# A change to a kernel

A Trainium2 kernel in Tile for eight cores. Each change is traced through the code before it is run; then its result is given, and at the end why.

## The inputs

From the reference program:

~~~python
kernel_name = 'mk_adaln_d1_jaxref_r4_fd6cbe'
~~~

The reference program's inputs, by name, type and shape, before any split over the cores:

~~~text
L0_attn_x: bfloat16 [2, 2048, 256]
L0_attn_Wq: bfloat16 [256, 256]
L0_attn_bq: bfloat16 [256]
L0_attn_Wk: bfloat16 [256, 256]
L0_attn_bk: bfloat16 [256]
L0_attn_Wv: bfloat16 [256, 256]
L0_attn_bv: bfloat16 [256]
L0_attn_Wo: bfloat16 [256, 256]
L0_attn_bo: bfloat16 [256]
L0_ffn_w_g: bfloat16 [256, 8]
L0_ffn_c_fc: bfloat16 [8, 256, 1024]
L0_ffn_c_proj: bfloat16 [8, 1024, 256]
L0_c: bfloat16 [2, 256]
L0_wmod: bfloat16 [256, 1536]
~~~

## The kernel

This version passes the check below.

~~~python
import numpy as np
import concourse.bass as bass
import concourse.tile as tile
from concourse import mybir
ACT = mybir.ActivationFunctionType
ALU = mybir.AluOpType
F32 = mybir.dt.float32
F16 = mybir.dt.float16
BF16 = mybir.dt.bfloat16
I32 = mybir.dt.int32
I16 = mybir.dt.int16
U32 = mybir.dt.uint32
GROUPS = [list(range(8))]
NQ = 512
CAP = 1280
NC16 = 784 + 256 + 256 + 2
KV = 2048 + 4 * 272
SC = float(np.sqrt(0.25 * 128.0 / np.log(2.0)))
EXPS = float(np.log(2.0) / 128.0)
DVE_EVERY = 9
LAG = 8
FINV = 5
GAP = 4
STEPS = 6
NWARM = 18
def input_shard_spec():
    return {
        "L0_attn_x": ("core_a", ("core_b", "hbm"), None),
        "L0_c": ("core_a", None),
    }
def _consts():
    pos = np.arange(2048, dtype=np.float32)
    inv = (1.0 / 10000.0 ** (np.arange(8, dtype=np.float32) / np.float32(8))).astype(np.float32)
    ang = pos[None, :] * inv[:, None]
    sin, cos = np.sin(ang).astype(np.float32) * SC, np.cos(ang).astype(np.float32) * SC
    tab = np.zeros((4, 128, 2, 512), np.float16)
    c16 = np.tile(cos, (16, 1))
    s16 = np.tile(sin, (16, 1))
    for q in range(4):
        tab[q, :, 0] = c16[:, 512 * q : 512 * q + 512]
        tab[q, :, 1] = s16[:, 512 * q : 512 * q + 512]
    c = np.zeros((128, NC16), np.float16)
    c[:, 0:128] = np.eye(128)
    c[:, 128:256] = np.triu(np.ones((128, 128)))
    for par in range(2):
        for h in range(4):
            for d in range(16):
                c[64 * par + 16 * h + d, 256 + 128 * par + 32 * h + d] = 1.0
                c[64 * par + 16 * h + d, 784 + 128 * par + 32 * h + (d + 8) % 16] = 1.0 if d < 8 else -1.0
            c[4 * par + h, 512 + 128 * par + 32 * h + 16] = 1.0
    for p in range(128):
        c[p, 768 + p // 16] = 1.0
    c[:, 776:784] = np.arange(8)
    c[:, 1040:1296] = np.arange(1, 257)
    c[:, 1296] = np.arange(1, 129)
    c[:, 1297] = np.arange(129, 257)
    f = np.zeros((128, 2), np.float32)
    f[16::32, 0] = -8.0
    f[:, 1] = 1e-5
    before = np.zeros((8, 128, 8), np.float32)
    for r in range(8):
        before[r, :, :r] = 1.0
    return tab, c, f, before
def kernel(tc: tile.TileContext, ins: dict, outs: list) -> None:
    nc = tc.nc
    x_d = ins["L0_attn_x"]
    out_d = outs[0]
    tab_np, c16_np, cf_np, bef_np = _consts()
    tab_d = nc.inline_tensor(tab_np, name="ropetab")
    c16_d = nc.inline_tensor(c16_np, name="consts16")
    cf_d = nc.inline_tensor(cf_np, name="constsf")
    bef_d = nc.inline_tensor(bef_np, name="before")
    pid = nc.sync.partition_id()
    with (
        tc.sbuf_pool(name="const", bufs=1) as cp,
        tc.sbuf_pool(name="work", bufs=2) as wp,
        tc.sbuf_pool(name="pt", bufs=11) as ptp,
        tc.sbuf_pool(name="ep", bufs=2) as ep,
        tc.psum_pool(name="sps", bufs=3) as sps,
        tc.psum_pool(name="acc", bufs=2) as accp,
    ):
        def ps_tile(name):
            return sps.tile([128, 1024], F32, name=name, tag="s")
        def ac_tile(name, dt=F32):
            return accp.tile([128, 512] if dt == F32 else [128, 1024], dt, name=name, tag="acc")
        x_sb = cp.tile([128, 4, 256], BF16, name="x_sb")
        nc.sync.dma_start(x_sb[:], x_d.rearrange("a (i p) d -> p (a i) d", p=128))
        rows = cp.tile([1, 5, 256], BF16, name="rows")
        nc.scalar.dma_start(rows[:, 0, :], ins["L0_c"][:, :])
        wmod = cp.tile([128, 2, 1536], BF16, name="wmod", tag="wmod")
        wmod_v = ins["L0_wmod"].rearrange("(k p) n -> p k n", p=128)
        nc.scalar.dma_start(wmod[:, :, 0:512], wmod_v[:, :, 0:512])
        c16 = cp.tile([128, NC16], F16, name="c16")
        nc.scalar.dma_start(c16[:], c16_d[:, :])
        ident = c16[:, 0:128]
        tri = c16[:, 128:256]
        sel = [c16[:, 256:384], c16[:, 384:512]]
        selr = [c16[:, 784:912], c16[:, 912:1040]]
        selm = [c16[0:8, 512:640], c16[0:8, 640:768]]
        hmask = c16[:, 768:776]
        iota8 = c16[:, 776:784]
        iota = c16[:, 1040:1296]
        tokid = c16[:, 1296:1298]
        W = {n: cp.tile([128, 2, 256], BF16, name="w" + n) for n in "kqvo"}
        def wload(eng, n):
            eng.dma_start(W[n][:], ins["L0_attn_W" + n].rearrange("(k p) n -> p k n", p=128))
        wload(nc.sync, "k")
        for i, n in ((0, "k"), (1, "q"), (2, "v"), (3, "o")):
            nc.gpsimd.dma_start(rows[:, 1 + i, :], ins["L0_attn_b" + n][:].unsqueeze(0))
        tabs = cp.tile([128, 2, NQ], F16, name="tabs", tag="tabs")
        nc.sync.dma_start(tabs[:], tab_d[bass.ds(pid % 4, 1), :, :, :].rearrange("a p t n -> p (a t) n"))
        wload(nc.sync, "q")
        cf = cp.tile([128, 2], F32, name="cf")
        nc.gpsimd.dma_start(cf[:], cf_d[:, :])
        wload(nc.sync, "v")
        nc.gpsimd.dma_start(wmod[:, :, 512:1536], wmod_v[:, :, 512:1536])
        wload(nc.gpsimd, "o")
        bef = cp.tile([128, 8], F32, name="bef")
        nc.sync.dma_start(bef[:], bef_d[bass.ds(pid, 1), :, :].rearrange("a p e -> p (a e)"))
        wg = cp.tile([128, 2, 8], BF16, name="wg")
        nc.gpsimd.dma_start(wg[:], ins["L0_ffn_w_g"].rearrange("(k p) e -> p k e", p=128))
        kb = cf[:, 0:1]
        one1 = cp.tile([1, 1], BF16, name="one1")
        nc.vector.memset(one1[:], 1.0)
        ones = cp.tile([128, 128], F16, name="ones")
        nc.vector.memset(ones[:], 1.0)
        ones1 = cp.tile([1, 128], BF16, name="ones1")
        nc.vector.memset(ones1[:], 1.0)
        warm = cp.tile([128, 512], F16, name="warm", tag="warm")
        nc.vector.memset(warm[:], 0.0)
        wps0 = sps.tile([128, 1024], F32, name="wps0", tag="s")
        def warm_up(n):
            for _ in range(n):
                nc.tensor.matmul(wps0[:, 0:512], warm[:, 0:128], warm[:], start=True, stop=True)
        warm_up(NWARM)
        epst = cp.tile([128, 2], F32, name="epst")
        nc.vector.memset(epst[:], 1e-5)
        epsb = epst[:, 0:1]
        nc.scalar.activation(epst[:, 1:2], epsb, ACT.Sqrt)
        mine = cp.tile([128, KV], F16, name="mine")
        mine_k = mine[:, 0:2048].rearrange("p (g n) -> p g n", g=4)
        mine_v = mine[:, 2048:KV].rearrange("p (k h c) -> p k h c", k=4, h=16)
        nc.gpsimd.memset(mine[:, 2048:KV], 1.0)
        every = cp.tile([128, 8, KV], F16, name="every", tag="xch")
        kvall = cp.tile([128, 3, KV], F16, name="kvall", tag="kh")
        qS = cp.tile([128, 4, 512], F16, name="qS", tag="qS")
        cps = ac_tile("cps")
        for g in range(2):
            nc.tensor.matmul(cps[:, g : g + 1], rows[:, 0, 128 * g : 128 * g + 128], one1[:], start=True, stop=True)
        ccol = cp.tile([128, 2], F32, name="ccol")
        nc.vector.tensor_copy(ccol[:], cps[:, 0:2])
        th = cp.tile([128, 2], F32, name="th")
        nc.scalar.activation(th[:], ccol[:], ACT.Tanh, scale=0.5)
        hc = cp.tile([128, 2], F32, name="hc")
        nc.vector.tensor_scalar(hc[:], th[:], 0.5, 0.5, op0=ALU.mult, op1=ALU.add)
        silu = cp.tile([128, 2], F16, name="silu")
        nc.vector.tensor_tensor(silu[:], hc[:], ccol[:], op=ALU.mult)
        mps = ac_tile("mps")
        def modcol(dst, chunk):
            for g in range(2):
                for k in range(2):
                    nc.tensor.matmul(
                        dst[:, g : g + 1],
                        wmod[:, k, 256 * chunk + 128 * g : 256 * chunk + 128 * g + 128],
                        silu[:, k : k + 1],
                        start=k == 0, stop=k == 1,
                    )
        modcol(mps[:, 0:2], 0)
        modcol(mps[:, 2:4], 1)
        mcol = cp.tile([128, 4], F32, name="mcol")
        nc.vector.tensor_copy(mcol[:, 0:2], mps[:, 0:2])
        nc.vector.tensor_scalar(mcol[:, 2:4], mps[:, 2:4], 1.0, None, op0=ALU.add)
        bps = ac_tile("bps")
        for r in range(3):
            for g in range(2):
                nc.tensor.matmul(bps[:, 2 * r + g : 2 * r + g + 1], rows[:, 1 + r, 128 * g : 128 * g + 128], one1[:], start=True, stop=True)
        bcol = cp.tile([128, 6], F32, name="bcol")
        nc.vector.tensor_copy(bcol[:], bps[:, 0:6])
        def run(gen):
            for _ in gen:
                pass
        def rsqrt(dst, var, n, nm):
            v = cp.tile([128, n], F32, name="rv" + nm)
            a = cp.tile([128, n], F32, name="ra" + nm)
            hi = cp.tile([128, n], I32, name="rh" + nm)
            y = cp.tile([128, n], I32, name="ry" + nm)
            u = cp.tile([128, n], F32, name="ru" + nm)
            nc.vector.tensor_scalar(v[:], var, 1e-5, None, op0=ALU.add)
            yield "d"
            nc.vector.tensor_scalar(hi[:], v[:].bitcast(I32), 1, None, op0=ALU.arith_shift_right)
            yield "d"
            nc.vector.tensor_scalar(a[:], v[:], -0.5, None, op0=ALU.mult)
            nc.vector.tensor_scalar(y[:], hi[:], -1.0, float(0x5F3759DF), op0=ALU.mult, op1=ALU.add)
            cur = y[:].bitcast(F32)
            for it in range(2):
                yield "d"
                nc.vector.tensor_tensor(u[:], cur, cur, op=ALU.mult)
                yield "d"
                nc.vector.tensor_tensor(u[:], u[:], a[:], op=ALU.mult)
                yield "d"
                nxt = dst if it == 1 else cur
                nc.vector.scalar_tensor_tensor(nxt, u[:], 1.5, cur, op0=ALU.add, op1=ALU.mult)
            yield "d"
        def layernorm_T(src_f, n, hT, sh, sc, nm, newton):
            mv = cp.tile([128, n, 2], F32, name="mv" + nm)
            for i in range(n):
                st = wp.tile([128, 6], F32, name="st")
                nc.vector.bn_stats(st[:], src_f(i))
                yield "d"
                nc.vector.bn_aggr(mv[:, i, :], st[:])
            rs = cp.tile([128, n], F32, name="rs" + nm)
            yield "d"
            if newton:
                yield from rsqrt(rs[:], mv[:, :, 1], n, nm)
            else:
                sd = cp.tile([128, n], F32, name="sd" + nm)
                nc.scalar.activation(sd[:], mv[:, :, 1], ACT.Sqrt, bias=epsb)
                nc.vector.reciprocal(rs[:], sd[:])
            xn = (ptp if n == 4 else wp).tile([128, n, 256], F16, name="xn" + nm, tag="pt" if n == 4 else "xn")
            if n == 2:
                xnt[int(nm[1])] = xn
            for i in range(n):
                yield "d"
                nc.vector.tensor_scalar(xn[:, i, :], src_f(i), mv[:, i, 0:1], rs[:, i : i + 1], op0=ALU.subtract, op1=ALU.mult)
            yield "p"
            tp = ac_tile("tp" + nm, F16)
            tpv = tp[:, 0 : 256 * n].rearrange("p (g n) -> p g n", g=2)
            for i in range(n):
                for g in range(2):
                    nc.tensor.transpose(tpv[:, g, 128 * i : 128 * i + 128], xn[:, i, 128 * g : 128 * g + 128], ident)
            yield "e"
            nc.vector.tensor_scalar(hT[:, 0, :], tpv[:, 0, :], sc[:, 0:1], sh[:, 0:1], op0=ALU.mult, op1=ALU.add)
            nc.scalar.activation(hT[:, 1, :], tpv[:, 1, :], ACT.Identity, bias=sh[:, 1:2], scale=sc[:, 1:2])
        hT = cp.tile([128, 2, 512], F16, name="hT", tag="hT")
        run(layernorm_T(lambda i: x_sb[:, i, :], 4, hT, mcol[:, 0:2], mcol[:, 2:4], "1", False))
        warm_up(8)
        def project(n, G, ps):
            for k in range(2):
                nc.tensor.matmul(ps, W[n][:, k, 128 * G : 128 * G + 128], hT[:, k, :], start=k == 0, stop=k == 1)
        def rope_spread(ps, ev, sp, extra):
            tt = ptp.tile([128, 2, 512], F16, name="tt", tag="pt")
            for a in range(2):
                nc.vector.tensor_tensor(tt[:, a, :], ev[:], tabs[:, a, :], op=ALU.mult)
            for par in range(2):
                o = sp[:, 512 * par : 512 * par + 512]
                nc.tensor.matmul(o, sel[par], tt[:, 0, :], start=True, stop=False)
                nc.tensor.matmul(o, selr[par], tt[:, 1, :], start=False, stop=extra is None)
                if extra is not None:
                    nc.tensor.matmul(o, selm[par], extra, start=False, stop=True)
        ksum = cp.tile([128, 2], F32, name="ksum")
        km = cp.tile([128, 2, 8], F16, name="km")
        kqev = cp.tile([128, 4, 512], F16, name="kqev", tag="kq")
        kev, qev = kqev[:, 0:2, :], kqev[:, 2:4, :]
        kps = ps_tile("kps")
        for G in range(2):
            project("k", G, kps[:, 512 * G : 512 * G + 512])
        qps = ps_tile("qps")
        for G in range(2):
            project("q", G, qps[:, 512 * G : 512 * G + 512])
        def do_k(G):
            nc.scalar.activation(kev[:, G, :], kps[:, 512 * G : 512 * G + 512], ACT.Identity, bias=bcol[:, G : G + 1])
            junk = wp.tile([128, 128], F16, name="junk")
            nc.scalar.activation(junk[:], kev[:, G, 0:512:4], ACT.Abs, accum_out=ksum[:, G : G + 1])
            nc.vector.tensor_scalar(km[:, G, :], hmask, ksum[:, G : G + 1], 1.0 / 128.0, op0=ALU.mult, op1=ALU.mult)
            sp = ps_tile("ksp")
            rope_spread(None, kev[:, G, :], sp, None)
            nc.scalar.activation(mine[:, 1024 * G : 1024 * G + 1024], sp[:], ACT.Identity, bias=kb)
        def do_q(G):
            nc.scalar.activation(qev[:, G, :], qps[:, 512 * G : 512 * G + 512], ACT.Identity, bias=bcol[:, 2 + G : 3 + G])
            aq = wp.tile([128, 512], F16, name="aq", tag="jk")
            nc.vector.tensor_scalar(aq[:].bitcast(I16), qev[:, G, :].bitcast(I16), 0x7FFF, None, op0=ALU.bitwise_and)
            mp = ac_tile("mp")
            nc.tensor.matmul(mp[0:8, :], km[:, G, :], aq[:], start=True, stop=True)
            mrow = wp.tile([8, 512], F16, name="mrow")
            nc.vector.tensor_scalar(mrow[:], mp[0:8, :], 1.42 * SC * SC / 8.0, None, op0=ALU.mult)
            sp = ps_tile("qsp")
            rope_spread(None, qev[:, G, :], sp, mrow[:])
            nc.vector.tensor_copy(qS[:, 2 * G : 2 * G + 2, :].rearrange("p a n -> p (a n)"), sp[:])
        do_k(0)
        do_q(0)
        do_k(1)
        vps = ps_tile("vps")
        for t in range(4):
            for k in range(2):
                nc.tensor.matmul(vps[:, 256 * t : 256 * t + 256], hT[:, k, 128 * t : 128 * t + 128], W["v"][:, k, :], start=k == 0, stop=k == 1)
        nc.scalar.copy(mine_v[:, :, :, 0:16], vps[:].rearrange("p (k h c) -> p k h c", k=4, h=16))
        with tc.collective(replica_groups=GROUPS, shared_outs=[every[:]], sems=1) as cc:
            (recv,) = cc.sems
            inc = cc.remote_dma_broadcast_einops(every[:], mine[:], remote_sem=recv, repeat="R p f -> S p R f")
            cc.wait_inc(recv, inc, acquire=[every[:]])
        do_q(1)
        base = (pid // 4) * 4
        for j in range(1, 4):
            slot = base + ((pid + j) % 4)
            last_copy = nc.sync.dma_start(kvall[:, j - 1, :], every[:, bass.ds(slot, 1), :].rearrange("p a f -> p (a f)"))
        wall = cp.tile([128, 2, 8, 2048], BF16, name="wall", tag="xch")
        wfc = wall[:, 0, :, :].rearrange("p e (k n) -> p e k n", k=2)
        wpj = wall[:, 1, :, :].rearrange("p e (k n) -> p e k n", k=8)
        for e in range(8):
            for eng_t, src in ((wfc, ins["L0_ffn_c_fc"]), (wpj, ins["L0_ffn_c_proj"])):
                w = nc.sync.dma_start(eng_t[:, e, :, :], src[e, :, :].rearrange("(k p) n -> p k n", p=128))
                tc.add_manual_dep(w.ins, last_copy.ins.name, mybir.DependencyInfo(mybir.DependencyClass.Sync, mybir.DependencyReason.DATA), reason="weights behind exchange")
        mcol2 = cp.tile([128, 4], F32, name="mcol2")
        gate = cp.tile([128, 2, 256], F32, name="gate")
        xb = cp.tile([128, 4, 256], F32, name="xb", tag="xy")
        wog = cp.tile([128, 2, 256], F16, name="wog")
        silb = cp.tile([128, 2, 128], F16, name="silb")
        bvc = cp.tile([128, 2, 128], F16, name="bvc")
        for k in range(2):
            nc.gpsimd.tensor_scalar(silb[:, k, :], ones[:], silu[:, k : k + 1], None, op0=ALU.mult)
            nc.gpsimd.tensor_scalar(bvc[:, k, :], ones[:], bcol[:, 4 + k : 5 + k], None, op0=ALU.mult)
        def late_setup():
            mps2 = ac_tile("mps2")
            modcol(mps2[:, 0:2], 3)
            modcol(mps2[:, 2:4], 4)
            yield "e"
            nc.vector.tensor_copy(mcol2[:, 0:2], mps2[:, 0:2])
            nc.vector.tensor_scalar(mcol2[:, 2:4], mps2[:, 2:4], 1.0, None, op0=ALU.add)
            yield "p"
            gcp = cp.tile([128, 512], F32, name="gcp", tag="hT")
            gsg = cp.tile([128, 512], F32, name="gsg", tag="gsg")
            gps = ac_tile("gps")
            for a, ch in enumerate((2, 5)):
                for k in range(2):
                    nc.tensor.matmul(gps[:, 256 * a : 256 * a + 256], silb[:, k, :], wmod[:, k, 256 * ch : 256 * ch + 256], start=k == 0, stop=k == 1)
            yield "e"
            nc.vector.tensor_copy(gcp[:], gps[:])
            nc.gpsimd.tensor_scalar(gsg[:], gcp[:], 0.0, 2.0, op0=ALU.is_ge, op1=ALU.mult)
            nc.gpsimd.tensor_scalar(gsg[:], gsg[:], -1.0, None, op0=ALU.add)
            nc.gpsimd.tensor_tensor(gcp[:], gcp[:], gsg[:], op=ALU.mult)
            nc.gpsimd.tensor_scalar(gcp[:], gcp[:], 0.25, None, op0=ALU.max)
            nc.gpsimd.tensor_tensor(gate[:].rearrange("p a n -> p (a n)"), gcp[:], gsg[:], op=ALU.mult)
            yield "p"
            obp = ac_tile("obp")
            for k in range(2):
                nc.tensor.matmul(obp[:, 0:256], bvc[:, k, :], W["o"][:, k, :], start=k == 0, stop=False)
            nc.tensor.matmul(obp[:, 0:256], ones1[:], rows[:, 4, :], start=False, stop=True)
            obg = cp.tile([128, 256], F32, name="obg")
            yield "e"
            nc.vector.tensor_copy(obg[:], obp[:, 0:256])
            nc.gpsimd.tensor_tensor(obg[:], obg[:], gate[:, 0, :], op=ALU.mult)
            for i in range(4):
                nc.gpsimd.tensor_tensor(xb[:, i, :], x_sb[:, i, :], obg[:], op=ALU.add)
            for k in range(2):
                nc.gpsimd.tensor_tensor(wog[:, k, :], W["o"][:, k, :], gate[:, 0, :], op=ALU.mult)
        ctx = cp.tile([128, 4, 256], F16, name="ctx")
        lden = cp.tile([128, 4, 4, 4], F32, name="lden")
        part = cp.tile([128, 2, 4, 136], F32, name="part", tag="part")
        accb = ac_tile("accb")
        def ktile(j):
            return mine_k if j == 0 else kvall[:, j - 1, 0:2048].rearrange("p (g n) -> p g n", g=4)
        def vtile(j):
            v = mine[:, 2048:KV] if j == 0 else kvall[:, j - 1, 2048:KV]
            return v.rearrange("p (k h c) -> p k h c", k=4, h=16)
        def exp_vector(pt, s, pool):
            i0 = ep.tile([128, 2, 512], I16, name="i0")
            m0 = ep.tile([128, 2, 512], I16, name="m0")
            z0 = ep.tile([128, 2, 512], F16, name="z0")
            mul = nc.gpsimd if pool else nc.vector
            for a in range(2):
                nc.vector.tensor_scalar(i0[:, a, :], s[:, 512 * a : 512 * a + 512], 16256.0, 0.0, op0=ALU.add, op1=ALU.max)
            for a in range(2):
                nc.vector.tensor_scalar(m0[:, a, :], i0[:, a, :], 127, None, op0=ALU.bitwise_and)
            for a in range(2):
                mul.tensor_scalar(z0[:, a, :], m0[:, a, :], -128.0, 0.00269, op0=ALU.add, op1=ALU.mult)
            for a in range(2):
                mul.tensor_tensor(z0[:, a, :], z0[:, a, :], m0[:, a, :], op=ALU.mult)
            def last():
                for a in range(2):
                    nc.vector.tensor_tensor(pt[:, 512 * a : 512 * a + 512].bitcast(I16), z0[:, a, :], i0[:, a, :], op=ALU.add)
            return last
        class Group:
            def __init__(self, hf, g, n, done):
                self.hf, self.g, self.left, self.done = hf, g, n, done
                self.acc, self.fresh = accb[:, 0:136].rearrange("p (a b c) -> p a b c", a=2, b=4), True
        class Small:
            def __init__(self):
                self.q, self.gens, self.tag, self.at = [], [], "d", 0
            def step(self, now, pe_ok):
                if self.q:
                    self.q.pop(0)()
                    self.at = now
                    return True
                while self.gens:
                    if self.tag == "p" and (not pe_ok or now - self.at < GAP):
                        return False
                    if self.tag == "e" and now - self.at < 1:
                        return False
                    try:
                        self.tag = next(self.gens[0])
                        self.at = now
                        return True
                    except StopIteration:
                        self.gens.pop(0)
                        self.tag = "p"
                return False
        def exp_vector(pt, s, pool, step):
            i0 = ep.tile([128, 2, 512], I16, name="i0")
            m0 = ep.tile([128, 2, 512], I16, name="m0")
            z0 = ep.tile([128, 2, 512], F16, name="z0")
            mul = nc.gpsimd if pool else nc.vector
            for a in range(2):
                nc.vector.tensor_scalar(i0[:, a, :], s[:, 512 * a : 512 * a + 512], 16256.0, 0.0, op0=ALU.add, op1=ALU.max)
            for a in range(2):
                nc.vector.tensor_scalar(m0[:, a, :], i0[:, a, :], 127, None, op0=ALU.bitwise_and)
                step()
            for a in range(2):
                mul.tensor_scalar(z0[:, a, :], m0[:, a, :], -128.0, 0.00269, op0=ALU.add, op1=ALU.mult)
                if not pool:
                    step()
            for a in range(2):
                mul.tensor_tensor(z0[:, a, :], z0[:, a, :], m0[:, a, :], op=ALU.mult)
                if not pool:
                    step()
            def last():
                for a in range(2):
                    nc.vector.tensor_tensor(pt[:, 512 * a : 512 * a + 512].bitcast(I16), z0[:, a, :], i0[:, a, :], op=ALU.add)
                    step()
            return last
        def attention(phases, small, starts, ends):
            pend, fin = [], []
            last = [None, None]
            units = []
            for hf, js, done, vec, pool in phases:
                n = 0
                for g in range(4):
                    kts = [(j, t) for j in js for t in (0, 2)]
                    for i, (j, t) in enumerate(kts):
                        for hp in range(2):
                            units.append((hf, g, j, t, hp, done, n in vec, pool, 2 * len(kts) if i == 0 and hp == 0 else 0))
                            n += 1
            def pv(item):
                gr, j, t, hp, pt, _ = item
                vv = vtile(j)
                for h2 in range(2):
                    for t2 in range(2):
                        for qt in range(2):
                            nc.tensor.matmul(
                                gr.acc[:, qt, 2 * hp + h2, :],
                                pt[:, h2, t2, 128 * qt : 128 * qt + 128],
                                vv[:, t + t2, 4 * gr.g + 2 * hp + h2, :],
                                start=gr.fresh, stop=True, skip_group_check=True,
                            )
                            gr.fresh = False
                gr.left -= 1
                if gr.left == 0:
                    ops = gr.done(gr.hf, gr.g, gr.acc)
                    ops.pop(0)()
                    small.q.extend(ops)
                    if gr.g == 3 and (gr.hf, gr.done) in ends:
                        small.gens.append(ends[(gr.hf, gr.done)])
            def scores(unit):
                hf, g, j, t, hp = unit[:5]
                kk = ktile(j)
                s = ps_tile("sc")
                for t2 in range(2):
                    for h2 in range(2):
                        h = 2 * hp + h2
                        last[0] = nc.tensor.matmul(
                            s[:, 512 * h2 + 256 * t2 : 512 * h2 + 256 * t2 + 256],
                            kk[32 * h : 32 * h + 17, g, 128 * (t + t2) : 128 * (t + t2) + 128],
                            qS[32 * h : 32 * h + 17, g, 256 * hf : 256 * hf + 256],
                            start=True, stop=True,
                        )
                return s
            for p in range(0, len(units), 2):
                ss = [scores(units[p]), scores(units[p + 1])]
                for now in (p, p + 1):
                    hf, g, j, t, hp, done, vec, pool, first = units[now]
                    if now in starts:
                        small.gens.append(starts[now])
                    if first:
                        gr = Group(hf, g, first, done)
                    s = ss[now - p]
                    pt = ptp.tile([128, 2, 2, 256], BF16, name="pt", tag="pt")
                    ptf = pt[:].rearrange("p a t n -> p (a t n)")
                    if vec:
                        fin.append((now + (FINV if pool else 0), exp_vector(ptf, s, pool, lambda: small.step(now, False))))
                    else:
                        last[1] = nc.scalar.activation(ptf, s[:], ACT.Exp, scale=EXPS)
                    pend.append((gr, j, t, hp, pt, now + LAG))
                    for f in [x for x in fin if x[0] <= now]:
                        fin.remove(f)
                        f[1]()
                for it in [x for x in pend if x[5] <= now]:
                    pend.remove(it)
                    pv(it)
                for _ in range(STEPS):
                    small.step(now, True)
            for f in fin:
                f[1]()
            for it in pend:
                pv(it)
            while small.q:
                small.q.pop(0)()
            return last
        def finish_ops(hf, g, acc, addp):
            tot = wp.tile([128, 2, 4, 17], F32, name="tot")
            rl = wp.tile([128, 2, 4], F32, name="rl")
            tf, af = tot[:].rearrange("p a b c -> p (a b c)"), acc.rearrange("p a b c -> p (a b c)")
            ld = lden[:, 2 * hf : 2 * hf + 2, g, :]
            return [
                lambda: nc.vector.tensor_tensor(tf, af, part[:, hf, g, :], op=ALU.add),
                lambda: nc.vector.tensor_copy(ld, tot[:, :, :, 16]),
                lambda: nc.vector.reciprocal(rl[:], ld),
                lambda: nc.vector.tensor_tensor(
                    ctx[:, 2 * hf : 2 * hf + 2, 64 * g : 64 * g + 64].rearrange("p q (h c) -> p q h c", h=4),
                    tot[:, :, :, 0:16],
                    rl[:].unsqueeze(3).to_broadcast([128, 2, 4, 16]),
                    op=ALU.mult,
                ),
            ]
        def save(hf, g, acc):
            return [lambda: nc.vector.tensor_copy(part[:, hf, g, :], acc.rearrange("p a b c -> p (a b c)"))]
        x2 = cp.tile([128, 4, 256], F32, name="x2")
        h2T = cp.tile([128, 2, 512], F16, name="h2T")
        top = cp.tile([128, 4, 8], F32, name="top")
        topi = cp.tile([128, 4, 8], U32, name="topi")
        oh = cp.tile([128, 4, 2, 8], F16, name="oh")
        pr = cp.tile([128, 4, 2], F32, name="pr")
        rank = cp.tile([128, 4, 2, 8], F32, name="rank")
        rlm = cp.tile([128, 4, 8], F32, name="rlm")
        lcnt = cp.tile([128, 2, 8], F32, name="lcnt")
        xnt = {}
        OH, h2g, ys = [None, None], [None, None], [None, None]
        def gather(hf, shift):
            if OH[hf] is None:
                OH[hf] = cp.tile([128, 2, 8, 128], F16, name=f"OH{hf}", tag=("wmod", "part")[hf])
                h2g[hf] = cp.tile([128, 2, 1024], F16, name=f"h2g{hf}", tag=("h2g0", "xy")[hf])
            r = rlm[:, 2 * hf : 2 * hf + 2, :]
            if shift:
                r2 = wp.tile([128, 2, 8], F32, name="r2")
                nc.vector.tensor_scalar(r2[:], r, -float(shift), None, op0=ALU.add)
                r = r2[:]
            for e in range(8):
                nc.gpsimd.tensor_scalar(OH[hf][:, 1, e, :], iota[:, 0:128], r[:, 1, e : e + 1], None, op0=ALU.is_equal)
            for e in (0, 4):
                yield "d"
                nc.vector.tensor_tensor(
                    OH[hf][:, 0, e : e + 4, :], iota[:, 0:128].unsqueeze(1).to_broadcast([128, 4, 128]),
                    r[:, 0, e : e + 4].unsqueeze(2).to_broadcast([128, 4, 128]), op=ALU.is_equal,
                )
            for d in range(2):
                yield "p" if d == 0 else "d"
                ps = ps_tile("gp")
                for q4 in range(2):
                    for i in range(2):
                        nc.tensor.matmul(
                            ps[:, 512 * q4 : 512 * q4 + 512], xnt[hf][:, i, 128 * d : 128 * d + 128],
                            OH[hf][:, i, 4 * q4 : 4 * q4 + 4, :].rearrange("p e s -> p (e s)"), start=i == 0, stop=i == 1,
                        )
                if d == 0:
                    nc.vector.tensor_scalar(h2g[hf][:, d, :], ps[:], mcol2[:, 2 + d : 3 + d], mcol2[:, d : d + 1], op0=ALU.mult, op1=ALU.add)
                else:
                    nc.scalar.activation(h2g[hf][:, d, :], ps[:], ACT.Identity, bias=mcol2[:, d : d + 1], scale=mcol2[:, 2 + d : 3 + d])
        def pair(hf, e0, behind=None):
            if ys[hf] is None:
                ys[hf] = cp.tile([128, 8, 256], F16, name=f"y{hf}", tag=("kq", "qS")[hf])
            hids = []
            for e in (e0, e0 + 1):
                ps = ps_tile("f1")
                for m in range(8):
                    for k in range(2):
                        mm = nc.tensor.matmul(ps[:, 128 * m : 128 * m + 128], wfc[:, e, k, 128 * m : 128 * m + 128], h2g[hf][:, k, 128 * e : 128 * e + 128], start=k == 0, stop=k == 1)
                        if behind is not None:
                            follow(mm, behind[0])
                hid = ptp.tile([128, 8, 128], F16, name="hid", tag="pt")
                ge = nc.scalar.activation(hid[:].rearrange("p a n -> p (a n)"), ps[:], ACT.Gelu)
                if behind is not None:
                    follow(ge, behind[1])
                hids.append(hid)
            f2 = ac_tile("f2")
            for a, e in enumerate((e0, e0 + 1)):
                for m in range(8):
                    nc.tensor.matmul(f2[:, 256 * a : 256 * a + 256], hids[a][:, m, :], wpj[:, e, m, :], start=m == 0, stop=m == 7)
            nc.vector.tensor_tensor(
                ys[hf][:, e0 : e0 + 2, :], f2[:].rearrange("p (a n) -> p a n", a=2),
                gate[:, 1, :].unsqueeze(1).to_broadcast([128, 2, 256]), op=ALU.mult,
            )
        def follow(a, b):
            tc.add_manual_dep(a.ins, b.ins.name, mybir.DependencyInfo(mybir.DependencyClass.NoSync, mybir.DependencyReason.DATA), reason="experts behind attention")
        def combine(hf, dst):
            tw = ac_tile("tw")
            for e in range(8):
                for i in range(2):
                    nc.tensor.matmul(tw[:, 2 * e : 2 * e + 2], OH[hf][:, i, e, :], wtr[:, 2 * hf + i, e, :], start=i == 0, stop=i == 1)
            tws = wp.tile([128, 16], F32, name="tws")
            nc.vector.tensor_copy(tws[:], tw[:, 0:16])
            S = [ptp.tile([128, 4, 256], F16, name="S", tag="pt") for _ in range(2)]
            for e in range(8):
                nc.vector.tensor_scalar(S[e // 4][:, e % 4, :], iota, tws[:, 2 * e : 2 * e + 1], tws[:, 2 * e + 1 : 2 * e + 2], op0=ALU.is_equal, op1=ALU.mult)
            out = ac_tile("mo")
            for i in range(2):
                for e in range(8):
                    nc.tensor.matmul(out[:, 256 * i : 256 * i + 256], S[e // 4][:, e % 4, 128 * i : 128 * i + 128], ys[hf][:, e, :], start=e == 0, stop=e == 7)
            x = x2[:, 2 * hf : 2 * hf + 2, :].rearrange("p t n -> p (t n)")
            nc.vector.tensor_tensor(x if dst is None else dst, out[:], x, op=ALU.add)
        def after(hf):
            ts = (2 * hf, 2 * hf + 1)
            t0, t1 = ts[0], ts[0] + 2
            ctv = ac_tile("ctp", F16)[:, 0:512].rearrange("p (g n) -> p g n", g=2)
            ctxT = wp.tile([128, 2, 256], F16, name="ctxT")
            for g in range(2):
                for i, t in enumerate(ts):
                    nc.tensor.transpose(ctv[:, g, 128 * i : 128 * i + 128], ctx[:, t, 128 * g : 128 * g + 128], ident)
            yield "e"
            nc.vector.tensor_copy(ctxT[:], ctv)
            yield "p"
            wps = ac_tile("wps")
            for i, t in enumerate(ts):
                for k in range(2):
                    nc.tensor.matmul(wps[:, 256 * i : 256 * i + 256], ctxT[:, k, 128 * i : 128 * i + 128], wog[:, k, :], start=k == 0, stop=k == 1)
            yield "e"
            nc.vector.tensor_tensor(x2[:, t0:t1, :], wps[:].rearrange("p (t n) -> p t n", t=2), xb[:, t0:t1, :], op=ALU.add)
            yield "d"
            yield from layernorm_T(lambda i: x2[:, ts[i], :], 2, h2T[:, :, 256 * hf : 256 * hf + 256], mcol2[:, 0:2], mcol2[:, 2:4], f"2{hf}", True)
            yield "p"
            lps = ac_tile("lps")
            for i, t in enumerate(ts):
                for k in range(2):
                    nc.tensor.matmul(lps[:, 8 * i : 8 * i + 8], h2T[:, k, 128 * t : 128 * t + 128], wg[:, k, :], start=k == 0, stop=k == 1)
            lg = wp.tile([128, 2, 8], F32, name="lg")
            yield "e"
            nc.vector.tensor_copy(lg[:].rearrange("p a b -> p (a b)"), lps[:, 0:16])
            for i, t in enumerate(ts):
                yield "d"
                nc.vector.max(top[:, t, :], lg[:, i, :])
            for i, t in enumerate(ts):
                yield "d"
                nc.vector.max_index(topi[:, t, :], top[:, t, :], lg[:, i, :])
            yield "d"
            tif = wp.tile([128, 2, 2], F32, name="tif")
            nc.vector.tensor_copy(tif[:], topi[:, t0:t1, 0:2])
            yield "d"
            for i, t in enumerate(ts):
                for k in range(2):
                    nc.vector.tensor_scalar(oh[:, t, k, :], iota8, tif[:, i, k : k + 1], None, op0=ALU.is_equal)
            yield "d"
            mm = wp.tile([128, 2, 8], F16, name="mm")
            nc.vector.tensor_tensor(mm[:], oh[:, t0:t1, 0, :], oh[:, t0:t1, 1, :], op=ALU.add)
            dl = wp.tile([128, 2], F32, name="dl")
            nc.vector.tensor_tensor(dl[:], top[:, t0:t1, 0], top[:, t0:t1, 1], op=ALU.subtract)
            yield "p"
            tth = wp.tile([128, 2], F32, name="tth")
            nc.scalar.activation(tth[:], dl[:], ACT.Tanh, scale=0.5)
            rps = ac_tile("rps")
            nc.tensor.matmul(rps[:, 32:40], tri, mm[:, 0, :], start=True, stop=True)
            nc.tensor.matmul(rps[:, 40:48], ones[:], mm[:, 0, :], start=True, stop=False)
            nc.tensor.matmul(rps[:, 40:48], tri, mm[:, 1, :], start=False, stop=True)
            for i in range(2):
                nc.tensor.matmul(rps[:, 48:56], ones[:], mm[:, i, :], start=i == 0, stop=i == 1)
            for i, t in enumerate(ts):
                for tt in range(t + 1):
                    nc.tensor.matmul(
                        rps[:, 16 * i : 16 * i + 16], tri if tt == t else ones[:],
                        oh[:, tt, :, :].rearrange("p k e -> p (k e)"), start=tt == 0, stop=tt == t,
                    )
            yield "e"
            nc.vector.tensor_tensor(rlm[:, t0:t1, :], rps[:, 32:48].rearrange("p (t e) -> p t e", t=2), mm[:], op=ALU.mult)
            yield "d"
            nc.vector.tensor_copy(rank[:, t0:t1, :, :].rearrange("p t k e -> p (t k e)"), rps[:, 0:32])
            nc.vector.tensor_copy(lcnt[:, hf, :], rps[:, 48:56])
            yield "d"
            yield from gather(hf, 0)
            yield "d"
            nc.vector.tensor_scalar(pr[:, t0:t1, 0], tth[:], 0.5, 0.5, op0=ALU.mult, op1=ALU.add)
            nc.vector.tensor_scalar(pr[:, t0:t1, 1], tth[:], -0.5, 0.5, op0=ALU.mult, op1=ALU.add)
        fast = lambda hf, g, acc: finish_ops(hf, g, acc, True)
        E = mybir.EngineType
        vec = lambda lo, hi: [u for u in range(lo, hi) if (u * 2) % DVE_EVERY < 2]
        a0 = after(0)
        small = Small()
        with tc.manual_schedule(engines={E.PE, E.Activation, E.DVE, E.Pool}):
            behind = attention(
                [
                    (0, [0], save, range(5, 16, 6), False),
                    (1, [0], save, range(1, 16, 6), False),
                    (0, [1, 2, 3], fast, vec(0, 48), True),
                    (1, [1, 2, 3], fast, vec(0, 43), True),
                ],
                small, {3: late_setup()}, {(0, fast): a0},
            )
        run(a0)
        okt = cp.tile([128, 64], F32, name="okt")
        okh = cp.tile([128, 64], F32, name="okh")
        ldf = lden[:].rearrange("p a b c -> p (a b c)")
        nc.vector.tensor_scalar(okt[:], ldf, 1e-27, None, op0=ALU.is_ge)
        nc.vector.tensor_scalar(okh[:], ldf, 1e35, None, op0=ALU.is_le)
        ok2 = cp.tile([128, 64], F16, name="ok2")
        nc.vector.tensor_tensor(ok2[:], okt[:], okh[:], op=ALU.mult)
        okp = ac_tile("okp")
        nc.tensor.matmul(okp[:, 0:64], ones[:], ok2[:], start=True, stop=True)
        oks = cp.tile([128, 1], F32, name="oks")
        nc.vector.reduce_sum(oks[:], okp[:, 0:64], axis=mybir.AxisListType.X)
        oki = cp.tile([128, 1], I32, name="oki")
        nc.vector.tensor_copy(oki[:], oks[:])
        pair(0, 0, behind)
        okv = nc.values_load(oki[0:1, 0:1], min_val=0, max_val=8192)
        with tc.If(okv < 8192):
            kga = [ptp.tile([128, 2, 512], F16, name="kg", tag="pt") for _ in range(2)]
            qg = cp.tile([128, 512], F16, name="qg", tag="warm")
            vg = cp.tile([128, 16, 4, 17], F16, name="vg", tag="tabs")
            with tc.For_i(0, 4, 1) as gi:
                nc.vector.tensor_copy(qg[:], qS[:, bass.ds(gi, 1), :].rearrange("p a n -> p (a n)"))
                for j in range(4):
                    nc.vector.tensor_copy(kga[j // 2][:, j % 2, :], ktile(j)[:, bass.ds(gi, 1), :].rearrange("p a n -> p (a n)"))
                    nc.vector.tensor_copy(vg[:, 4 * j : 4 * j + 4, :, :], vtile(j)[:, :, bass.ds(gi * 4, 4), :])
                mx = wp.tile([128, 4, 4], F32, name="mx")
                for h in range(4):
                    for qt in range(4):
                        m2 = wp.tile([128, 2], F32, name="m2")
                        for jj in range(2):
                            s = ps_tile("smx")
                            for a in range(2):
                                nc.tensor.matmul(
                                    s[:, 512 * a : 512 * a + 512],
                                    qg[32 * h : 32 * h + 16, 128 * qt : 128 * qt + 128],
                                    kga[jj][32 * h : 32 * h + 16, a, :],
                                    start=True, stop=True,
                                )
                            nc.vector.reduce_max(m2[:, jj : jj + 1], s[:], axis=mybir.AxisListType.X)
                        nc.vector.tensor_tensor(mx[:, qt, h : h + 1], m2[:, 0:1], m2[:, 1:2], op=ALU.max)
                mxh = wp.tile([128, 4, 4], F16, name="mxh")
                nc.vector.tensor_scalar(mxh[:], mx[:], 0.125, None, op0=ALU.mult)
                mtp = ac_tile("mtp", F16)
                for qt in range(4):
                    nc.tensor.transpose(mtp[0:4, 128 * qt : 128 * qt + 128], mxh[:, qt, :], ident)
                mtr = wp.tile([4, 512], F16, name="mtr")
                nc.vector.tensor_copy(mtr[:], mtp[0:4, 0:512])
                for h in range(4):
                    nc.sync.dma_start(qg[32 * h + 16 : 32 * h + 17, :], mtr[h : h + 1, :])
                acc = accp.tile([128, 4, 4, 17], F32, name="accs", tag="acc")
                for kt in range(16):
                    for hp in range(2):
                        s = ps_tile("ss")
                        for h2 in range(2):
                            h = 2 * hp + h2
                            nc.tensor.matmul(
                                s[:, 512 * h2 : 512 * h2 + 512],
                                kga[kt // 8][32 * h : 32 * h + 17, (kt // 4) % 2, 128 * (kt % 4) : 128 * (kt % 4) + 128],
                                qg[32 * h : 32 * h + 17, :],
                                start=True, stop=True,
                            )
                        pt = ptp.tile([128, 2, 512], BF16, name="pts", tag="pt")
                        nc.scalar.activation(pt[:].rearrange("p a n -> p (a n)"), s[:], ACT.Exp, scale=EXPS)
                        for h2 in range(2):
                            for qt in range(4):
                                nc.tensor.matmul(
                                    acc[:, qt, 2 * hp + h2, :],
                                    pt[:, h2, 128 * qt : 128 * qt + 128],
                                    vg[:, kt, 2 * hp + h2, :],
                                    start=kt == 0 and hp == 0 and h2 == 0 and qt == 0, stop=True, skip_group_check=True,
                                )
                tot = wp.tile([128, 4, 4, 17], F32, name="tots")
                nc.vector.tensor_copy(tot[:], acc[:])
                rl = wp.tile([128, 4, 4], F32, name="rls")
                nc.vector.reciprocal(rl[:], tot[:, :, :, 16])
                res = wp.tile([128, 4, 4, 16], F16, name="res")
                nc.vector.tensor_tensor(res[:], tot[:, :, :, 0:16], rl[:].unsqueeze(3).to_broadcast([128, 4, 4, 16]), op=ALU.mult)
                nc.vector.tensor_copy(ctx[:, :, bass.ds(gi * 64, 64)], res[:].rearrange("p q h c -> p q (h c)"))
            run(after(0))
            pair(0, 0)
        a1 = after(1)
        for e in (2, 4, 6):
            for tag in a1:
                if tag == "p":
                    break
            for tag in a1:
                if tag == "p":
                    break
            pair(0, e)
        run(a1)
        rps = ac_tile("cps2")
        for t in range(4):
            nc.tensor.matmul(rps[:, 0:16], ones[:], oh[:, t, :, :].rearrange("p k e -> p (k e)"), start=t == 0, stop=t == 3)
        cnt = cp.tile([128, 16], F32, name="cnt")
        nc.vector.tensor_copy(cnt[:], rps[:, 0:16])
        cnts = cp.tile([128, 8, 16], F32, name="cnts")
        with tc.collective(replica_groups=GROUPS, shared_outs=[cnts[:]], sems=1) as cc:
            (recv,) = cc.sems
            inc = cc.remote_dma_broadcast_einops(cnts[:], cnt[:], remote_sem=recv, repeat="R p f -> S p R f")
            cc.wait_inc(recv, inc, acquire=[cnts[:]])
        off = cp.tile([128, 2, 8], F32, name="off")
        tmpc = cp.tile([128, 8, 16], F32, name="tmpc")
        nc.vector.tensor_tensor(tmpc[:], cnts[:], bef[:].unsqueeze(2).to_broadcast([128, 8, 16]), op=ALU.mult)
        nc.vector.reduce_sum(off[:].rearrange("p k e -> p (k e)"), tmpc[:].rearrange("p r c -> p c r"), axis=mybir.AxisListType.X)
        tot1 = cp.tile([128, 8], F32, name="tot1")
        nc.vector.reduce_sum(tot1[:], cnts[:, :, 0:8].rearrange("p r c -> p c r"), axis=mybir.AxisListType.X)
        nc.vector.tensor_tensor(off[:, 1, :], off[:, 1, :], tot1[:], op=ALU.add)
        wtr = cp.tile([128, 4, 8, 2], F16, name="wtr")
        for t in range(4):
            keep = wp.tile([128, 2, 8], F32, name="keep")
            nc.vector.tensor_tensor(keep[:], rank[:, t, :, :], off[:], op=ALU.add)
            kz = wp.tile([128, 2, 8], F32, name="kz")
            nc.vector.scalar_tensor_tensor(kz[:], keep[:], CAP + 0.5, oh[:, t, :, :], op0=ALU.is_lt, op1=ALU.mult)
            w1 = wp.tile([128, 8], F32, name="w1")
            nc.vector.tensor_scalar(w1[:], kz[:, 0, :], pr[:, t, 0:1], None, op0=ALU.mult)
            nc.vector.scalar_tensor_tensor(wtr[:, t, :, 1], kz[:, 1, :], pr[:, t, 1:2], w1[:], op0=ALU.mult, op1=ALU.add)
            nc.vector.tensor_copy(wtr[:, t, :, 0], tokid[:, t % 2 : t % 2 + 1].to_broadcast([128, 8]))
        ovf = cp.tile([128, 1], F32, name="ovf")
        nc.vector.reduce_max(ovf[:], lcnt[:].rearrange("p a e -> p (a e)"), axis=mybir.AxisListType.X)
        ovi = cp.tile([128, 1], I32, name="ovi")
        nc.vector.tensor_copy(ovi[:], ovf[:])
        ovv = nc.values_load(ovi[0:1, 0:1], min_val=0, max_val=256)
        for e in (0, 2):
            pair(1, e)
        with tc.If(ovv > 128):
            for hf in range(2):
                run(gather(hf, 128))
                for e in (0, 2, 4, 6):
                    pair(hf, e)
                combine(hf, None)
            for hf in range(2):
                run(gather(hf, 0))
                for e in (0, 2, 4, 6)[: 4 - 2 * hf]:
                    pair(hf, e)
        full2 = cp.tile([128, 2, 8, 512], BF16, name="full2", tag="kh")
        for hf in range(2):
            yo = cp.tile([128, 512], BF16, name=f"yo{hf}", tag=("hT", "gsg")[hf])
            if hf == 1:
                for e in (4, 6):
                    pair(1, e)
            combine(hf, yo[:])
            full = full2[:, hf, :, :]
            with tc.collective(replica_groups=GROUPS, shared_outs=[full], sems=1) as cc:
                (recv,) = cc.sems
                inc = cc.remote_dma_broadcast_einops(full, yo[:], remote_sem=recv, repeat="R p f -> S p R f")
                cc.wait_inc(recv, inc, acquire=[full])
            for i, eng in enumerate((nc.sync, nc.scalar)):
                eng.dma_start(
                    out_d.rearrange("b (q i p) d -> p (b q) i d", q=4, p=128)[:, :, 2 * hf + i, :],
                    full[:, :, 256 * i : 256 * i + 256],
                )
~~~

## The check

Each version is built for the chip and then run in the instruction-level simulator with its race detector on. The run must end, and the outputs must be finite and agree with the reference within bounds. A version can fail by a data race, a semaphore race, a deadlock, NaN or inf, wrong values, a read of memory that it has not written, or a refusal by the build. The simulator fills memory that was never written with NaN and refuses most reads of bytes that still belong to an earlier tile. Tile gives a tile its slot at its first write; tiles of one tag take their slots in the order in which the code first writes them, while other ready work may be reordered; a deadlock over slots is found when the kernel is built.

## Change 1, to the kernel above

~~~diff
--- before.py
+++ after.py
@@ -17,7 +17,8 @@
 KV = 2048 + 4 * 272
 SC = float(np.sqrt(0.25 * 128.0 / np.log(2.0)))
 EXPS = float(np.log(2.0) / 128.0)
-DVE_EVERY = 9
+DVE_EVERY = 10
+DBG = True
 LAG = 8
 FINV = 5
 GAP = 4
@@ -389,6 +390,7 @@
                     try:
                         self.tag = next(self.gens[0])
                         self.at = now
+                        DBG and print('STEP', now, self.tag)
                         return True
                     except StopIteration:
                         self.gens.pop(0)
@@ -478,7 +480,7 @@
                         fin.append((now + (FINV if pool else 0), exp_vector(ptf, s, pool, lambda: small.step(now, False))))
                     else:
                         last[1] = nc.scalar.activation(ptf, s[:], ACT.Exp, scale=EXPS)
-                    pend.append((gr, j, t, hp, pt, now + LAG))
+                    pend.append((gr, j, t, hp, pt, min(now + LAG, max(now + 2, len(units) - 5))))
                     for f in [x for x in fin if x[0] <= now]:
                         fin.remove(f)
                         f[1]()
~~~

### Trace

1. The hunks in diff order.
   - `DVE_EVERY` 9 → 10: alters the list `vec(lo, hi)`, so which units of phases 3 and 4 go to `exp_vector` instead of ACT `Exp`.
   - `DBG = True`: a Python name only.
   - `DBG and print(...)` in `Small.step`: host text while the kernel is traced.
   - The due time in `pend.append`: from `now + LAG` to `min(now + LAG, max(now + 2, len(units) - 5))`. It decides where `pv(it)` reads `pt` (tag "pt", 11 slots) and writes `accb`.

2. The print. Could it disturb the generator? It follows `self.at = now` inside the `try`, uses `now` (a parameter) and `self.tag`, and raises no StopIteration. `DBG` is a module global. It emits no instruction. Closed.

3. The unit numbering. Each phase runs 4 groups × 2·len(js) tile pairs × 2 hp. With `js=[0]` that is 16 units, with `[1,2,3]` it is 48. Phases start at units 0, 16, 32 and 80, and `len(units)` = 128, so `len(units) - 5` = 123. `n` is reset per phase, so `n in vec` counts inside a phase.

4. The new vec lists. `(u * 2) % 10 < 2` holds for u = 0, 5, 10, ... `vec(0, 48)` gives 0..45, global units 32, 37, ..., 77. `vec(0, 43)` gives 0..40, global units 80, 85, ..., 115, 120. Two vec units never share a pair p, p+1 (spacing 5). The ep pool has 2 bufs and `last()` runs 5 units later: `fin` is filled at `now`, then entries with `x[0] <= now` run. At unit 85, `exp_vector(85)` writes a new `i0` while unit 80's is still open, and unit 80's `last()` follows in that same trip. Two slots hold both, and unit 90 first writes after unit 80's `last()`. Closed for the slots.

5. The due times, by hand.
   - now = 0: min(8, max(2, 123)) = 8.
   - now = 64: min(72, 123) = 72.
   - now = 115: min(123, 123) = 123.
   - now = 116: min(124, 123) = 123.
   - now = 120: min(128, max(122, 123)) = 123.
   - now = 121: 123. now = 122: 124. now = 127: 129, flushed after the loop.
   So up to unit 115 nothing moves; from 116 to 125, `pv` comes earlier.

6. Does an earlier `pv` still come after the writer of its `pt`? For an ACT unit the `nc.scalar.activation(ptf, ...)` is traced before the append, so any later due time is after it. For a vec unit nothing in `exp_vector`'s body writes `pt`: only `last()` does, through `nc.vector.tensor_tensor(pt[:, 512 * a : ...].bitcast(I16), z0..., i0...)`. With `pool=True` that closure enters `fin` at `now + FINV` = now + 5.

7. Vec unit 115: `last()` at 120, `pv` at 123. In order. Vec unit 80: 85 and 88. In order. Phases 1 and 2 use `pool=False`, so `last()` runs in the same trip. In order.

8. Vec unit 120: `fin` holds 125, `pend` holds 123. Trip p = 122: the inner loop runs now = 122 and 123; `x[0] <= now` compares 125 with 123 and leaves the closure waiting. Then, with now = 123, `[x for x in pend if x[5] <= now]` takes units 116 to 121, and 120 among them (115 also). `pv` issues eight matmuls with `pt[:, h2, t2, ...]` as stationary operand. `last()` for this tile is issued in trip p = 124 at now = 125. With the old due time 128 it was flushed after that write.

9. Could something else order or fill it? The tile comes from `ptp.tile([128, 2, 2, 256], BF16, name="pt", tag="pt")` anew per unit, and no other line writes this `pt`. At the traced read it has no writer, hence no read-after-write edge; the later `last()` becomes a write after the read. PE, DVE, Pool and ACT are also under `tc.manual_schedule`, so the traced order stands on each engine. The matmuls have no data under that name: the tile gets its slot only at its first write, and its bytes are still unwritten or an earlier tile's.

10. Remaining places. Groups: unit 120 belongs to g = 3 (u 36..47, units 116 to 127), and pend stays in append order, so `gr.left` and `fresh` stay consistent. Earlier release of pt slots only eases the 11. Shifted `small.step` calls keep the generators in queue order, so `late_setup` still ends before `a0`.

11. Weighing. Step 8 is certain on every schedule, since it is in the traced order. It is a read of a tile before any write, met before any NaN or wrong output could be compared; no added wait cycle or operand rule comes before it. The forecast is failure by reading memory never written or still another tile's.

Verdict before the run: it reads memory that it has not written, or goes out of bounds (chance of passing: 3 in 100).

### Result

The version read memory that it had not written, or went out of bounds.

~~~text
concourse.bass_interp.WorkerFailure: Worker process crashed during simulation: 1 (exit code 1), 2 (exit code 1), 3 (exit code 1), 4 (exit code 1), 5 (exit code 1), 6 (exit code 1), 7 (exit code 1), 8 (exit code 1)
Worker 1 raised RuntimeError: Attempt to read data for sbuf tensor pt_2555 (id: 293) accessed memory that's potentially conflicting with
- pt_2432 (line 477, id: 280)
(The other workers' errors are in this exception's `raised`, and on stderr.)
~~~

## Trying a fix

Step 8 found this fault. The tile read, `pt_2555`, is likely unit 120's `pt`, and `pt_2432`, allocated at line 477, an earlier tile of the same tag. The closure needs the same tail cap as `pv`; capping it there keeps every new `pv` time.

~~~diff
--- before.py
+++ after.py
@@ -478,5 +478,5 @@
                     ptf = pt[:].rearrange("p a t n -> p (a t n)")
                     if vec:
-                        fin.append((now + (FINV if pool else 0), exp_vector(ptf, s, pool, lambda: small.step(now, False))))
+                        fin.append((min(now + (FINV if pool else 0), max(now, len(units) - 5)), exp_vector(ptf, s, pool, lambda: small.step(now, False))))
                     else:
                         last[1] = nc.scalar.activation(ptf, s[:], ACT.Exp, scale=EXPS)
~~~

Unit 120's closure becomes due at min(125, max(120, 123)) = 123. The inner loop runs it at now = 123, before the `pend` loop issues `pv`. Unit 115 stays at 120, and earlier units keep their times. The vector add now waits sooner for Pool's `z0`, whose operations come earlier, so no cycle arises. A small risk is the shifted generator steps, or a fault in the tail that the first stop hid. Chance of passing: 93 in 100.

The patched version was refused by the build.

~~~text
(TensorTensor: I-926)Source Kernel "test_kernel:timed_kernel"File "kernel.py",line 414 [INTERNAL_ERROR] [NCC_IBIR766] Instruction I-926 (TensorTensor) cannot run on engine Pool: the Pool engine does not support a mixed int/float TensorTensor (in0=float16, in1=int16). This is an instruction-specific engine requirement. Please check if the opcode is allowed to run on this engine with this exact instruction configuration. - Please open a support ticket at https:/issues/new. You may also be able to obtain more information using the 'XLA_IR_DEBUG' and 'XLA_HLO_DEBUG' environment variables.
~~~

### A second try, on top of the first

The read of `pt_2555` is not reported any more, and another fault shows, in the build. Line 414, counted back from `pt` at line 477, is `mul.tensor_tensor(z0[:, a, :], z0[:, a, :], m0[:, a, :], op=ALU.mult)` in the second `exp_vector`. With `pool` true, `mul` is `nc.gpsimd`; `z0` is float16 and `m0` is int16, the refused pair. Neither change 1 nor the first patch wrote that line, so the printed kernel already holds it. One repair is the product on an engine that takes both types. The first `exp_vector` is shadowed and never runs, and the other Pool `tensor_tensor` calls mix no integers. Multiplying on Vector inside `last()` needs no new tile and keeps the wait for Pool late.

~~~diff
--- before.py
+++ after.py
@@ -411,9 +411,10 @@
                 if not pool:
                     step()
-            for a in range(2):
-                mul.tensor_tensor(z0[:, a, :], z0[:, a, :], m0[:, a, :], op=ALU.mult)
-                if not pool:
-                    step()
+            for a in range(0 if pool else 2):
+                nc.vector.tensor_tensor(z0[:, a, :], z0[:, a, :], m0[:, a, :], op=ALU.mult)
+                step()
             def last():
+                for a in range(2 if pool else 0):
+                    nc.vector.tensor_tensor(z0[:, a, :], z0[:, a, :], m0[:, a, :], op=ALU.mult)
                 for a in range(2):
                     nc.vector.tensor_tensor(pt[:, 512 * a : 512 * a + 512].bitcast(I16), z0[:, a, :], i0[:, a, :], op=ALU.add)
~~~

No integer reaches a Pool `tensor_tensor`, and Vector already runs this same product for `pool=False`. The `step` calls keep their count. `m0` now lives until `last()`, as `i0` and `z0` do, so two slots still suffice: unit 90 first writes after unit 80's closure. Pool's `tensor_scalar` from int16 to float16 stays and was not named; a refusal of it, or some other hidden build fault, is the remaining risk. Chance of passing: 83 in 100.

The patched version passed the check.

The run confirms the two patches together; the patched version was not run on a chip. The cap puts the write of `pt` before its read at unit 123, which cures the first fault and keeps every new `pv` time. The second patch removes the refused pair but gives up Pool's share of that product.

## Why change 1 failed

The deciding rule, that a tile is written before it is read, comes from the code's order and the first message. Before the change every `pv` came at `now + LAG`, 8 units on, or in the flush after the loop, behind a write due at most `FINV` = 5 units on.

The second message gives its own ground: as it puts it, Pool does not support this mixed `tensor_tensor` (in0=float16, in1=int16), while the same product on Vector was built. The printed kernel passes with that Pool line, and change 1 reached the simulator with it, so the runs do not show why only the first patched version was refused for it.

On a chip (not run) the matmuls would take stale bytes as probabilities and give wrong sums: the code orders no write before them.

The trace in hindsight. The forecast was right, by the real cause. Step 8 decided it, and its 125 against 123 holds. Two slips change nothing. Step 8: "takes units 116 to 121, and 120 among them (115 also)"; unit 114, due 122, is taken as well, so 114 to 121. Step 4: "spacing 5"; between units 77 and 80 it is 3, though they still share no pair and at most two are open. The result settles step 9's alternative: the message reports bytes of an earlier tile. Step 10's conclusions about groups and generators agree with the pass of the patched version, which keeps the new `pv` times. The trace did not name the mixed product on Pool, a line outside the diff that the first patched version was refused for. No step rested on left-out lines.

To carry over. When the due time of a deferred consumer is shortened, compare it for every unit, the last ones above all, with the due time of any deferred producer of the same tile; here 123 against 125 for a unit whose write waits `FINV`.
